# A change to a kernel

A Trainium2 kernel in Tile. Each change is traced through the code before it is run; then its result is given, and at the end why.

## The inputs

The reference program's inputs, by name, type and shape:

~~~text
L0_attn_x: float32 [4, 1024, 256]
L0_attn_Wqkvg: float32 [1024, 256]
L0_attn_bqkvg: float32 [1024]
L0_attn_wave_frequency: float32 [16]
L0_attn_wave_damping: float32 [16]
L0_attn_wave_phase: float32 [16]
L0_attn_field_coupling: float32 [16, 16]
L0_attn_Wout: float32 [256, 256]
L0_attn_bout: float32 [256]
L0_ffn_w_gate: float32 [704, 256]
L0_ffn_w_up: float32 [704, 256]
L0_ffn_w_down: float32 [256, 704]
L1_attn_w_qkv: float32 [256, 768]
L1_attn_w_out: float32 [256, 256]
L1_attn_b_out: float32 [256]
L1_ffn_Wr: float32 [256, 8]
L1_ffn_Wg: float32 [8, 256, 512]
L1_ffn_Wu: float32 [8, 256, 512]
L1_ffn_Wd: float32 [8, 512, 256]
L1_ffn_Sg: float32 [256, 512]
L1_ffn_Su: float32 [256, 512]
L1_ffn_Sd: float32 [512, 256]
~~~

## The kernel

This version passes the check below. Parts that the changes do not touch are left out, as marked.

~~~python
from contextlib import ExitStack
import concourse.bass as bass
import concourse.tile as tile
from concourse import mybir
from concourse.masks import make_identity
F32 = mybir.dt.float32
FR = mybir.dt.float32r
BF = mybir.dt.bfloat16
I32 = mybir.dt.int32
U32 = mybir.dt.uint32
AF = mybir.ActivationFunctionType
ALU = mybir.AluOpType
AX = mybir.AxisListType
PSUM = bass.MemoryType.PSUM
DRAM = bass.MemoryType.DRAM
P = 128
T = 4096
NB = 4
NS = 1024
D = 256
H = 16
HD = 16
G = 512
I = 704
NE = 8
ED = 512
TWO_PI = 6.283185307179586
PI = 3.141592653589793
def _split_2pi():
    import numpy as np
    c1 = np.float32(6.28125)
    c2 = np.float32(TWO_PI - 6.28125)
    c2 = np.frombuffer((np.frombuffer(c2.tobytes(), np.uint32) & np.uint32(0xFFFFF000)).tobytes(), np.float32)[0]
    c3 = np.float32(TWO_PI - float(c1) - float(c2))
    return float(c1), float(c2), float(c3)
class Net:
    def __init__(self, tc, ctx, a, out):
        self.tc, self.nc, self.a, self.out = tc, tc.nc, a, out
        self.ctx = ctx
        self.const = ctx.enter_context(tc.tile_pool(name="const", bufs=1))
        self.dram = ctx.enter_context(tc.tile_pool(name="dram", bufs=1, space=DRAM))
        self.ps = None
        self.n = 0
    def nm(self, s):
        self.n += 1
        return f"{s}_{self.n}"
    def mm(self, dt=F32):
        return self.ps.tile([P, 512], dt, tag="mm", name=self.nm("mm"))
    def mm3(self, out, wh, wl, xh, xl, first, last):
        nc = self.nc
        nc.tensor.matmul(out, wh, xh, start=first, stop=False)
        nc.tensor.matmul(out, wl, xh, start=False, stop=False)
        nc.tensor.matmul(out, wh, xl, start=False, stop=last)
    def split(self, hi, lo, src, he="act", le="dve"):
        nc = self.nc
        if he == "act":
            nc.scalar.activation(hi, src, AF.Copy)
        elif he == "dve":
            nc.vector.tensor_copy(hi, src)
        eng = nc.vector if le == "dve" else nc.gpsimd
        eng.tensor_tensor(lo, src, hi.bitcast(F32), ALU.subtract)
    def setup(self):
        nc = self.nc
        c = self.const
        self.ident = c.tile([P, P], F32, name="ident")
        make_identity(nc, self.ident)
        self.mhalf = c.tile([P, 8], F32, name="mhalf")
        nc.gpsimd.memset(self.mhalf, -0.5)
    def load_split(self, pool, ap, n, name, ring):
        nc = self.nc
        hi = pool.tile([P, 2, n], FR, name=name + "h")
        lo = pool.tile([P, 2, n], FR, name=name + "l")
        step = min(n, 512)
# ... lines 74 to 81 left out
    def layernorm(self, pool, xs, sums, n, dve=False):
        nc = self.nc
        t = lambda tag: pool.tile([P, n], F32, tag=tag, bufs=2, name=self.nm(tag))
        nm, ss, rs, nb = t("ln_nm"), t("ln_ss"), t("ln_rs"), t("ln_nb")
        nc.vector.tensor_scalar(nm, sums, -1.0 / D, None, ALU.mult)
        for j in range(n):
            jk = pool.tile([P, D], BF, tag="ln_jk", bufs=2, name=self.nm("ln_jk"))
            nc.scalar.activation(jk, xs[j], AF.Square, bias=nm[:, j : j + 1], accum_out=ss[:, j : j + 1])
        nc.vector.tensor_scalar(rs, ss, 1.0 / D, 1e-5, ALU.mult, ALU.add)
        if dve:
            rs = self.rsqrt(t, rs)
        else:
            nc.gpsimd.tensor_tensor(rs, rs, self.mhalf[:, :n], ALU.pow)
        nc.vector.tensor_tensor(nb, nm, rs, ALU.mult)
        for j in range(n):
            nc.scalar.activation(xs[j], xs[j], AF.Identity, bias=nb[:, j : j + 1], scale=rs[:, j : j + 1])
    def rsqrt(self, t, v):
        V = self.nc.vector
        y, h, q = t("rq_y"), t("rq_h"), t("rq_q")
        yi = y.bitcast(I32)
        V.tensor_scalar(yi, v.bitcast(I32), 1, None, ALU.logical_shift_right)
        V.tensor_scalar(yi, yi, -1.0, float(0x5F3759DF), ALU.mult, ALU.add)
        V.tensor_scalar(h, v, -0.5, None, ALU.mult)
        for _ in range(3):
            V.tensor_tensor(q, y, y, ALU.mult)
            V.tensor_tensor(q, q, h, ALU.mult)
            V.scalar_tensor_tensor(y, q, 1.5, y, ALU.add, ALU.mult)
        return y
    def resid(self, x, ps, sums, j, scale=1.0):
        self.nc.vector.scalar_tensor_tensor(x, ps, scale, x, ALU.mult, ALU.add, accum_out=sums[:, j : j + 1])
    def wave_tables(self, wp, wtp):
# ... lines 113 to 115 left out
        MAGIC = 1.5 * 2.0**23
        w = wtp
        if True:
            par = w.tile([P, 3], F32, name="par")
            nc.sync.dma_start(out=par, in_=a["wavepar"])
            ti = w.tile([P, 64], I32, name="ti")
            nc.gpsimd.iota(ti, pattern=[[1, 64]], base=0, channel_multiplier=64)
            nc.vector.tensor_scalar(ti, ti, 511, None, ALU.bitwise_and)
            tf = w.tile([P, 64], F32, name="tf")
            nc.vector.tensor_copy(tf, ti)
            om = par[:, 0:1]
            omh = w.tile([P, 1], F32, name="omh")
            oml = w.tile([P, 1], F32, name="oml")
            nc.vector.tensor_scalar(omh.bitcast(U32), om.bitcast(U32), 0xFFFFF000, None, ALU.bitwise_and)
            nc.vector.tensor_tensor(oml, om, omh, ALU.subtract)
            def t(name):
                return w.tile([P, 64], F32, name=name)
# ... lines 133 to 135 left out
            def rounded(dst, src):
                nc.vector.tensor_scalar(dst, src, 1.0 / TWO_PI, MAGIC, ALU.mult, ALU.add)
                nc.vector.tensor_scalar(dst, dst, MAGIC, None, ALU.subtract)
            def reduce2pi(dst, src):
                nc.vector.scalar_tensor_tensor(dst, n, -C1, src, ALU.mult, ALU.add)
                nc.vector.scalar_tensor_tensor(dst, n, -C2, dst, ALU.mult, ALU.add)
                nc.vector.scalar_tensor_tensor(dst, n, -C3, dst, ALU.mult, ALU.add)
# ... lines 143 to 156 left out
            scr = self.dram.tile([4, 16, 512], F32, name="tabs")
            for i, o in enumerate(outs):
                nc.sync.dma_start(out=scr[i].rearrange("h (j u) -> (h j) u", u=64), in_=o)
            for i, nm in enumerate(("cw", "sw", "cp", "sp")):
                for cc in range(2):
                    tb = wp.tile([P, 512], F32, name=f"tab_{nm}{cc}")
                    nc.sync.dma_start(out=tb, in_=scr[i, cc * 8 : cc * 8 + 8, None, :].broadcast_to([8, 16, 512]))
                    tabs[nm, cc] = tb
            ed = w.tile([P, 1], F32, name="ed")
            nc.scalar.activation(ed, par[:, 1:2], AF.Exp)
            nc.vector.tensor_scalar(ed, ed, 1.0, None, ALU.add)
            aq = w.tile([P, 1], F32, name="aq")
            nc.vector.reciprocal(aq, ed)
            lna = w.tile([P, 1], F32, name="lna")
# ... lines 171 to 175 left out
            sm = w.tile([P, 1], F32, name="sm")
            nc.vector.tensor_reduce(sm, ka, AX.X, ALU.add, apply_absolute_value=True)
            rsel = w.tile([P, 16], F32, name="rsel")
# ... lines 179 to 183 left out
            nrm = w.tile([16, 1], F32, name="nrm")
            nc.vector.tensor_scalar(nrm, pn[:16, :1], 1e-8, None, ALU.max)
            rn = w.tile([16, 1], F32, name="rn")
            nc.vector.reciprocal(rn, nrm)
            fc = w.tile([16, 16], F32, name="fc")
            nc.sync.dma_start(out=fc, in_=a["field_coupling"])
            mx = w.tile([16, 1], F32, name="mx")
            nc.vector.tensor_reduce(mx, fc, AX.X, ALU.max, negate=True)
            ef = w.tile([16, 16], F32, name="ef")
            es = w.tile([16, 1], F32, name="es")
            nc.scalar.activation(ef, fc, AF.Exp, bias=mx, accum_out=es)
            ei = w.tile([16, 1], F32, name="ei")
# ... lines 196 to 199 left out
            ct = w.tile([16, 16], F32, name="ct")
            nc.vector.tensor_scalar(ct, pt[:16, :16], rn, 0.5, ALU.mult, ALU.mult)
            esel = w.tile([16, 256], F32, name="esel")
# ... lines 203 to 205 left out
            dm = w.tile([P, 16], I32, name="dm")
            nc.gpsimd.iota(dm, pattern=[[-1, 16]], base=16, channel_multiplier=1)
            nc.vector.tensor_scalar(dm, dm, 15, None, ALU.bitwise_and)
            dmf = w.tile([P, 16], F32, name="dmf")
# ... lines 210 to 212 left out
            for kc in range(2):
                pm = self.mm()
                nc.tensor.matmul(pm[:, :16], esel[:, kc * P : (kc + 1) * P], ct, start=True, stop=True)
                m16 = w.tile([P, 16], F32, name=f"m16_{kc}")
                nc.vector.tensor_copy(m16, pm[:, :16])
                m = w.tile([P, 256], F32, name=f"m_{kc}")
# ... lines 219 to 224 left out
                mh = wp.tile([P, 256], FR, name=f"cmh{kc}")
                ml = wp.tile([P, 256], FR, name=f"cml{kc}")
# ... lines 227 to 229 left out
            dpar = w.tile([P, 2], F32, name="dpar")
            nc.sync.dma_start(out=dpar, in_=a["damp2"])
            self.av = wp.tile([P, 2], F32, name="av")
            e2 = w.tile([P, 2], F32, name="e2")
# ... lines 234 to 237 left out
    def attn0_setup(self, wp, wk):
        nc, a = self.nc, self.a
        self.bq = wp.tile([P, 8], F32, name="bq")
        nc.sync.dma_start(out=self.bq, in_=a["bq2"])
        self.wqh = wp.tile([P, 2, 1024], FR, name="wqh")
        self.wql = wp.tile([P, 2, 1024], FR, name="wql")
        self.woh = wp.tile([P, 2, 256], FR, name="woh")
        self.wol = wp.tile([P, 2, 256], FR, name="wol")
        self.bgh = wp.tile([P, 2], F32, name="bgh")
        nc.vector.tensor_scalar(self.bgh, self.bq[:, 6:8], 0.5, None, ALU.mult)
        self.bo = wp.tile([P, 256], F32, name="bo")
        wq = a["WqkvgT"].rearrange("(c p) m -> p c m", p=P)
        wo = a["WoutT"].rearrange("(c p) m -> p c m", p=P)
        def part(dh, dl, src):
            raw = wk.tile([P, 512], F32, tag="t", bufs=self.tb, name=self.nm("st"))
            v = raw.rearrange("p (c n) -> p c n", c=2)
            nc.sync.dma_start(out=v, in_=src)
            self.split(dh, dl, v)
        ps = [
            lambda cs=slice(m * 256, (m + 1) * 256): part(self.wqh[:, :, cs], self.wql[:, :, cs], wq[:, :, cs]) for m in (1, 2, 0, 3)
        ]
        def last():
            part(self.woh, self.wol, wo)
            nc.sync.dma_start(out=self.bo, in_=a["bout"].to_broadcast([P, 256]))
        return ps + [last]
    def attn0_load(self, b, blk, wk):
        nc, a = self.nc, self.a
        t0 = b * NS + blk * 512
        xh = wk.tile([P, 2, 512], FR, tag="xh", bufs=2, name=self.nm("xh"))
        xl = wk.tile([P, 2, 512], FR, tag="xl", bufs=2, name=self.nm("xl"))
        src = a["xT"][:, t0 : t0 + 512].rearrange("(c p) t -> p c t", p=P)
        for kc in range(2):
            xr = wk.tile([P, 512], F32, tag="t", bufs=self.tb, name=self.nm("xr"))
            nc.sync.dma_start(out=xr, in_=src[:, kc, :])
            self.split(xh[:, kc, :], xl[:, kc, :], xr, le="pool" if b or not blk else "dve")
        self.a0[b, blk] = (xh, xl)
    def attn0_units(self, b, wk, X):
        nc, a = self.nc, self.a
        tt = lambda n: wk.tile([P, 512], F32, tag="t", bufs=self.tb, name=self.nm(n))
# ... lines 277 to 279 left out
        def proj(m, blk):
            xh, xl = self.a0[b, blk]
            ps = self.mm()
            for kc in range(2):
                ms = slice(m * P, (m + 1) * P)
                self.mm3(ps, self.wqh[:, kc, ms], self.wql[:, kc, ms], xh[:, kc, :], xl[:, kc, :], kc == 0, kc == 1)
            return ps
        def elu1(m, blk):
            ps = proj(m, blk)
            e, r, f = tt("e"), tt("r"), tt("f")
            nc.scalar.activation(e, ps, AF.Exp, bias=self.bq[:, m : m + 1])
            nc.scalar.activation(r, ps, AF.Relu, bias=self.bq[:, m : m + 1])
            nc.vector.scalar_tensor_tensor(f, e, 1.0, r, ALU.min, ALU.add)
            return f
        def kv(c, blk):
# ... lines 295 to 298 left out
            if blk == 1:
                s = wk.tile([P, 1], F32, tag=f"sb{c}", name=self.nm("sb"))
# ... lines 301 to 319 left out
            ch = wk.tile([P, 512], FR, tag=f"ch{c}", bufs=1, name=self.nm("ch"))
            cl = wk.tile([P, 512], FR, tag=f"cl{c}", bufs=1, name=self.nm("cl"))
            self.split(ch, cl, cv)
            sb["h", c], sb["l", c] = ch, cl
        def gate(blk):
            for c in range(2):
                qf = elu1(c, blk)
                pg = proj(6 + c, blk)
                tg = tt("tg")
                nc.scalar.activation(tg, pg, AF.Tanh, bias=self.bgh[:, c : c + 1], scale=0.5)
                q = wk.tile([P, 512], F32, tag="qg", bufs=5, name=self.nm("qg"))
                nc.vector.scalar_tensor_tensor(q, tg, 1.0, qf, ALU.add, ALU.mult)
                qg[blk, c] = q
        def couple():
            for mc in range(2):
# ... lines 335 to 338 left out
                fc = wk.tile([P, 1], F32, tag=f"fc{mc}", name=self.nm("fc"))
# ... lines 340 to 343 left out
                new = lambda tag: wk.tile([P, 512], FR, tag=tag, bufs=self.ob, name=self.nm("oh"))
# ... lines 345 to 351 left out
        def load(half):
            t0 = b * NS + half * 512
            c0 = t0 // P
            ins = nc.sync.dma_start(out=X[:, c0 : c0 + 4, :], in_=a["xN"][t0 : t0 + 512, :].rearrange("(j p) d -> p j d", p=P))
            self.tc.keep_in_program_order(ins)
            x = X[:, c0 : c0 + 4, :]
            nc.gpsimd.tensor_tensor(x, x, self.bo[:, None, :].broadcast_to([P, 4, 256]), ALU.add)
        def outp(half):
            c0 = (b * NS + half * 512) // P
            res = []
            sums = wk.tile([P, 4], F32, tag="sums", bufs=2, name=self.nm("sums"))
# ... lines 363 to 384 left out
    def quant(self, pool, src, shape, tag, bufs=2, xn_eng="dve", out_eng="dve", m_eng="act"):
# ... lines 386 to 389 left out
        nb = n // 16
        v = lambda t: t.rearrange("p (b k) -> p b k", k=16)
        bc = lambda t: t[:, :, None].broadcast_to([P, nb, 16])
        am = pool.tile([P, nb], F32, tag="am" + tag, bufs=bufs, name=self.nm("am"))
        nc.vector.tensor_reduce(am, v(src), AX.X, ALU.max, apply_absolute_value=True)
        ns = pool.tile([P, nb], F32, tag="ns" + tag, bufs=bufs, name=self.nm("ns"))
        nc.vector.tensor_scalar(ns, am, -1.0 / 6.0, -1e-12, ALU.mult, ALU.min)
        r = pool.tile([P, nb], F32, tag="rr" + tag, bufs=bufs, name=self.nm("rr"))
        nc.vector.reciprocal(r, ns)
        mxn = 704 if tag == "h" else n
        xn = pool.tile([P, mxn], F32, tag="xn" + tag, bufs=bufs, name=self.nm("xn"))
# ... lines 401 to 404 left out
        else:
            r2 = pool.tile([P, nb], F32, tag="r2" + tag, bufs=bufs, name=self.nm("r2"))
            nc.gpsimd.tensor_scalar(r2, r, shrink, 1.0, ALU.mult, ALU.mult)
            nc.gpsimd.tensor_tensor(v(xn), v(src), bc(r2), ALU.mult)
        m = pool.tile([P, mxn], F32, tag="qm" + tag, bufs=bufs, name=self.nm("qm"))
# ... lines 410 to 423 left out
    def ffn_setup(self, wp, st):
        nc, a = self.nc, self.a
        self.c0n = self.const.tile([P, 1], F32, name="c0n")
        nc.gpsimd.memset(self.c0n, -1.5 * 2.0**22)
        self.wgh = wp.tile([P, 2, 2, 704], FR, name="wgh")
        self.wgl = wp.tile([P, 2, 2, 704], FR, name="wgl")
        self.wdh = wp.tile([P, 6, 256], FR, name="wdh")
        self.wdl = wp.tile([P, 6, 256], FR, name="wdl")
        nc.vector.memset(self.wdh[0:64, 5, :].bitcast(F32), 0.0)
        nc.vector.memset(self.wdl[0:64, 5, :].bitcast(F32), 0.0)
        def up(gi, nm, part):
            wt = st.tile([P, 704], F32, tag="h", bufs=2, name=self.nm("w"))
# ... lines 436 to 452 left out
        def down(rt):
            w = st.tile([P, 704], F32, tag="h", bufs=2, name=self.nm("wd"))
# ... lines 455 to 469 left out
    def ffn_units(self, blk, wk, X):
        nc = self.nc
        st = {}
        def f1(j):
            x = X[:, blk * 4 + j, :]
            xq = self.quant(wk, x, [256], "x", xn_eng="pool", out_eng="pool")
            pt = self.mm()
            for kc in range(2):
                nc.tensor.transpose(pt[:, kc * P : (kc + 1) * P], xq[:, kc * P : (kc + 1) * P], self.ident)
            xh = wk.tile([P, 256], FR, tag="fxh", name=self.nm("fxh"))
            xl = wk.tile([P, 256], FR, tag="fxl", name=self.nm("fxl"))
            self.split(xh, xl, pt[:, :256])
            st["x", j] = (xh, xl)
        def f2(j):
            xh, xl = st["x", j]
            h = wk.tile([P, 704], F32, tag="h", bufs=2, name=self.nm("h"))
            for hf in range(2):
                cs = slice(hf * 352, (hf + 1) * 352)
                gu = []
                for gi, tag in enumerate(("G", "U")):
                    pg = self.gu.tile([P, 512], F32, tag=tag, name=self.nm(tag))
# ... lines 491 to 501 left out
        def f3(j):
            st["h", j] = self.quant(wk, st["h", j], [704], "h", xn_eng=self.hxn, m_eng=self.hm)
        def f4(j):
            h = st["h", j]
            hh = wk.tile([P, 6, P], FR, tag="hh", name=self.nm("hh"))
            hl = wk.tile([P, 6, P], FR, tag="hl", name=self.nm("hl"))
# ... lines 508 to 521 left out
            if j == 0:
                st["s"] = wk.tile([P, 4], F32, tag="sums", bufs=2, name=self.nm("sums"))
# ... lines 524 to 527 left out
    def fuse(self, wp, st, name, lT, r, mcs):
        nc = self.nc
        hi = wp.tile([P, 2, 256], FR, name=name + "h")
        lo = wp.tile([P, 2, 256], FR, name=name + "l")
        for mc in range(2):
            ps = self.mm()
            for kc in range(2):
                nc.tensor.matmul(ps[:, :256], lT(kc, mc), r(kc), start=kc == 0, stop=kc == 1)
            self.split(hi[:, mc, :], lo[:, mc, :], ps[:, :256])
        return hi, lo
    def attn1_setup(self, wp):
        nc, a = self.nc, self.a
        with self.tc.tile_pool(name="l1st", bufs=1, side="right", reuse_waits="tile") as st:
            wq = st.tile([P, 4, 256], F32, name="l1wq")
            nc.sync.dma_start(out=wq, in_=a["wqkvT"][0:512, :].rearrange("(c p) i -> p c i", p=P))
            wo = st.tile([P, 2, 256], F32, name="l1wo")
            nc.sync.dma_start(out=wo, in_=a["wout1"].rearrange("(c p) i -> p c i", p=P))
            ms = lambda mc: slice(mc * P, (mc + 1) * P)
            self.Ah, self.Al = self.fuse(wp, st, "A", lambda kc, mc: wq[:, kc, ms(mc)], lambda kc: wq[:, 2 + kc, :], 2)
            self.Bh, self.Bl = self.fuse(wp, st, "B", lambda kc, mc: wq[:, 2 + kc, ms(mc)], lambda kc: wo[:, kc, :], 2)
            self.bo1 = wp.tile([P, 256], F32, name="bo1")
            nc.sync.dma_start(out=self.bo1, in_=a["bout1"].to_broadcast([P, 256]))
            mf = st.tile([P, 256], F32, name="maskf")
            nc.gpsimd.memset(mf, 0.0)
            nc.gpsimd.affine_select(out=mf, in_=mf, pattern=[[-1, 256]], compare_op=ALU.is_ge, fill=-3.0e38, base=128, channel_multiplier=1)
            self.mask = wp.tile([P, 256], FR, name="mask")
            nc.vector.tensor_copy(self.mask, mf)
            self.identr = wp.tile([P, P], FR, name="identr")
            nc.vector.tensor_copy(self.identr, self.ident)
    def attn1_units(self, b, q, wk, X):
        nc = self.nc
        st = self.a1
        c0 = b * 8 + q * 4
        def prep():
            xh = wk.tile([P, 2, 640], FR, tag="x2h", bufs=2, name=self.nm("x2h"))
            xl = wk.tile([P, 2, 640], FR, tag="x2l", bufs=2, name=self.nm("x2l"))
            if q == 0:
                nc.gpsimd.memset(xh[:, :, 0:P].bitcast(F32), 0.0)
                nc.gpsimd.memset(xl[:, :, 0:P].bitcast(F32), 0.0)
            else:
                nc.gpsimd.tensor_copy(xh[:, :, 0:P], st["xh"][:, :, 512:640].bitcast(F32))
                nc.gpsimd.tensor_copy(xl[:, :, 0:P], st["xl"][:, :, 512:640].bitcast(F32))
            st["xh"], st["xl"] = xh, xl
            for kc in range(2):
                pt = self.mm()
                for j in range(4):
                    nc.tensor.transpose(pt[:, j * P : (j + 1) * P], X[:, c0 + j, kc * P : (kc + 1) * P], self.ident)
                self.split(xh[:, kc, P:640], xl[:, kc, P:640], pt)
            xb = X[:, c0 : c0 + 4, :]
            nc.gpsimd.tensor_tensor(xb, xb, self.bo1[:, None, :].broadcast_to([P, 4, 256]), ALU.add)
            yh = wk.tile([P, 2, 512], FR, tag="yh", bufs=1, name=self.nm("yh"))
            yl = wk.tile([P, 2, 512], FR, tag="yl", bufs=1, name=self.nm("yl"))
            for mc in range(2):
                py = self.mm()
                ms = slice(mc * P, (mc + 1) * P)
                for kc in range(2):
                    self.mm3(py, self.Ah[:, kc, ms], self.Al[:, kc, ms], xh[:, kc, P:640], xl[:, kc, P:640], kc == 0, kc == 1)
                self.split(yh[:, mc, :], yl[:, mc, :], py)
            st["y"] = (yh, yl)
        def sim(j):
            w = q * 4 + j
            xh, xl = st["xh"], st["xl"]
            yh, yl = st["y"]
            tk = slice(P + j * P, P + (j + 1) * P)
            pz = self.mm()
            o = pz[:, :256]
            for kc in range(2):
                nc.tensor.matmul(o, xh[:, kc, tk], self.Bh[:, kc, :], start=kc == 0, stop=False)
                nc.tensor.matmul(o, xh[:, kc, tk], self.Bl[:, kc, :], start=False, stop=False)
                nc.tensor.matmul(o, xl[:, kc, tk], self.Bh[:, kc, :], start=False, stop=kc == 1)
            zh = wk.tile([P, 256], FR, tag="zh", bufs=3, name=self.nm("zh"))
            zl = wk.tile([P, 256], FR, tag="zl", bufs=3, name=self.nm("zl"))
            self.split(zh, zl, o)
            st["z", w] = (zh, zl)
            psim = self.mm()
            s = psim[:, :256]
            ks = slice(j * P, (j + 2) * P)
            js = slice(j * P, (j + 1) * P)
            nc.tensor.matmul(s, self.identr, self.mask, start=True, stop=False)
            for kc in range(2):
                self.mm3(s, yh[:, kc, js], yl[:, kc, js], xh[:, kc, ks], xl[:, kc, ks], False, kc == 1)
            mx = wk.tile([P, 1], F32, tag="mx", bufs=3, name=self.nm("mx"))
            nc.vector.tensor_reduce(mx, s, AX.X, ALU.max)
            nm = wk.tile([P, 1], F32, tag="nmx", bufs=3, name=self.nm("nmx"))
            nc.vector.tensor_scalar(nm, mx, -1.0 / 16.0, None, ALU.mult)
            pe = wk.tile([P, 256], F32, tag="pe", name=self.nm("pe"))
            sm = wk.tile([P, 1], F32, tag="sm", bufs=3, name=self.nm("sm"))
            nc.scalar.activation(pe, s, AF.Exp, bias=nm, scale=1.0 / 16.0, accum_out=sm)
            ri = wk.tile([P, 1], F32, tag="ri", bufs=3, name=self.nm("ri"))
            nc.vector.reciprocal(ri, sm)
            st["p", w] = (pe, ri)
        def pv(j):
            w = q * 4 + j
            pe, ri = st["p", w]
            ppt = self.mm()
            kcs = [1] if w == 0 else [0, 1]
            for kc in kcs:
                nc.tensor.transpose(ppt[:, kc * P : (kc + 1) * P], pe[:, kc * P : (kc + 1) * P], self.ident)
            k0 = kcs[0] * P
            ph = wk.tile([P, 256], FR, tag="ph", name=self.nm("ph"))
            pl = wk.tile([P, 256], FR, tag="pl", name=self.nm("pl"))
            self.split(ph[:, k0:], pl[:, k0:], ppt[:, k0:256])
            po = self.mm()
            o = po[:, :256]
            for kc in kcs:
                ks = slice(kc * P, (kc + 1) * P)
                z_h, z_l = st["z", w - 1 + kc]
                nc.tensor.matmul(o, ph[:, ks], z_h, start=kc == kcs[0], stop=False)
                nc.tensor.matmul(o, ph[:, ks], z_l, start=False, stop=False)
                nc.tensor.matmul(o, pl[:, ks], z_h, start=False, stop=kc == 1)
            x = X[:, c0 + j, :]
            if j == 0:
                st["s"] = wk.tile([P, 4], F32, tag="sums1", bufs=2, name=self.nm("sums1"))
            self.resid(x, o, st["s"], j, ri)
            if j == 3:
                self.layernorm(wk, [X[:, c0 + k, :] for k in range(4)], st["s"], 4)
                nc.sync.dma_start(
                    out=self.x3d[c0 * P : (c0 + 4) * P, :].rearrange("(j p) d -> p j d", p=P), in_=X[:, c0 : c0 + 4, :]
                )
        return [
            [prep, lambda: sim(0)],
            [lambda: sim(1), lambda: pv(0)],
            [lambda: sim(2), lambda: pv(1)],
            [lambda: sim(3), lambda: pv(2), lambda: pv(3)],
        ]
    def moe_scratch(self):
        self.x3d = self.dram.tile([T, D], F32, name="x3d")
    def split_weights(self, wp, raw, tag):
        def part(i):
            cs = slice(i * 1024, (i + 1) * 1024)
            eh = wp.tile([P, 1024], FR, tag=f"{tag}h{i}", name=self.nm("eh"))
            el = wp.tile([P, 1024], FR, tag=f"{tag}l{i}", name=self.nm("el"))
            self.split(eh, el, raw[:, cs], le=self.wle[i])
            return eh, el
        return [lambda i=i: part(i) for i in range(3)]
    def load_weights(self, raw, g, u, d):
        for i, w in enumerate((g, u, d)):
            self.nc.sync.dma_start(
                out=raw[:, i * 1024 : (i + 1) * 1024].rearrange("p (c n) -> p c n", c=2 if i < 2 else 4),
                in_=w.rearrange("(c p) n -> p c n", p=P),
            )
    def shared_weights(self, wp, st):
        raw = st.tile([P, 3072], F32, name="shraw")
        self.load_weights(raw, self.a["Sg"], self.a["Su"], self.a["Sd"])
        self.sw = [u() for u in self.split_weights(wp, raw, "sw")]
    def router_setup(self, wp, st):
        nc, a = self.nc, self.a
        wr = st.tile([P, 2, 8], F32, name="wr")
        nc.sync.dma_start(out=wr, in_=a["Wr"].rearrange("(c p) e -> p c e", p=P))
        self.wrh = wp.tile([P, 2, 8], FR, name="wrh")
        self.wrl = wp.tile([P, 2, 8], FR, name="wrl")
        self.split(self.wrh, self.wrl, wr)
    def xt(self, wk, src):
        nc = self.nc
        xh = wk.tile([P, 2, 256], FR, tag="rxh", name=self.nm("rxh"))
        xl = wk.tile([P, 2, 256], FR, tag="rxl", name=self.nm("rxl"))
        pt = self.mm()
        for kc in range(2):
            for s in range(2):
                o = (kc * 2 + s) * P
                nc.tensor.transpose(pt[:, o : o + P], src(s)[:, kc * P : (kc + 1) * P], self.ident)
        v = pt.rearrange("p (c n) -> p c n", c=2)
        self.split(xh, xl, v)
        return xh, xl
    def router(self, xh, xl, L, tile):
        nc = self.nc
        pr = self.mm()
        for s in range(2):
            o = pr[:, s * 8 : (s + 1) * 8]
            ts = slice(s * P, (s + 1) * P)
            for kc in range(2):
                self.mm3(o, xh[:, kc, ts], xl[:, kc, ts], self.wrh[:, kc, :], self.wrl[:, kc, :], kc == 0, kc == 1)
        nc.vector.tensor_copy(L[:, tile * 2 : tile * 2 + 2, :], pr[:, :16].rearrange("p (c e) -> p c e", e=8))
    def expert(self, wk, w, x, emit):
        nc = self.nc
        st = {}
        def up(mp):
            xh, xl = x()
            if mp == 0:
                st["hh"] = wk.tile([P, 4, 256], FR, tag="rhh", name=self.nm("rhh"))
                st["hl"] = wk.tile([P, 4, 256], FR, tag="rhl", name=self.nm("rhl"))
            pg, pu = self.mm(), self.mm()
            for wi, ps in enumerate((pg, pu)):
                eh, el = w()[wi]
                for i in range(2):
                    m = mp * 2 + i
                    o = ps[:, i * 256 : (i + 1) * 256]
                    for kc in range(2):
                        ws = slice(kc * 512 + m * P, kc * 512 + (m + 1) * P)
                        self.mm3(o, eh[:, ws], el[:, ws], xh[:, kc, :], xl[:, kc, :], kc == 0, kc == 1)
            sg = wk.tile([P, 512], F32, tag="rsg", name=self.nm("sg"))
            nc.scalar.activation(sg, pg, AF.Silu)
            nc.vector.tensor_tensor(sg, sg, pu, ALU.mult)
            v = sg.rearrange("p (c n) -> p c n", c=2)
            self.split(st["hh"][:, mp * 2 : mp * 2 + 2, :], st["hl"][:, mp * 2 : mp * 2 + 2, :], v)
        def down():
            eh, el = w()[2]
            hh, hl = st["hh"], st["hl"]
            po = self.mm()
            for s in range(2):
                js = slice(s * P, (s + 1) * P)
                o = po[:, s * 256 : (s + 1) * 256]
                for k in range(4):
                    ws = slice(k * 256, (k + 1) * 256)
                    self.mm3(o, hh[:, k, js], hl[:, k, js], eh[:, ws], el[:, ws], k == 0, k == 3)
            emit(po.rearrange("p (s d) -> p s d", s=2))
        return [lambda: up(0), lambda: up(1), down]
    def shared_units(self, wk, X, tile, L=None):
        st = {}
        c0 = tile * 2
        def first():
            st["x"] = self.xt(wk, lambda s: X[:, c0 + s, :])
            if L is not None:
                self.router(*st["x"], L, tile)
        def emit(o):
            x = X[:, c0 : c0 + 2, :]
            self.nc.vector.tensor_tensor(x, o, x, ALU.add)
        return [[], [first]] + self.expert(wk, lambda: self.sw, lambda: st["x"], emit)
    def flat(self, us, full):
        return us[1] + (us[2:] if full else [])
    def pipeline(self, seq, ld):
        n = len(seq)
        def load(i):
            if i < n:
                for u in seq[i][0]:
                    u()
        def prep(i):
            if i >= n:
                return []
            p = seq[i][1]
            return p() if callable(p) else p
        for i in range(ld):
            load(i)
        for u in prep(0):
            u()
        for i in range(-1, n):
            load(i + 1 + ld)
            ps = prep(i + 2)
            for u in ps[:2]:
                u()
            if i + 1 < n:
                seq[i + 1][2]()
            for u in ps[2:3]:
                u()
            if i >= 0:
                seq[i][4]()
            if i + 1 < n:
                seq[i + 1][3]()
            for u in ps[3:]:
                u()
    def routing(self, rp, L, S):
        nc, tc = self.nc, self.tc
        V = nc.vector
# ... lines 781 to 785 left out
        def t(shape, dt=F32):
            n[0] += 1
            return rp.tile(shape, dt, name=f"rt{n[0]}")
# ... lines 789 to 818 left out
        mx = t([P, 32])
# ... lines 820 to 823 left out
        sm = t([P, 32])
# ... lines 825 to 844 left out
        self.wt = self.const.tile([P, 2, 32], F32, name="wt12")
        for k in range(2):
            V.tensor_tensor(self.wt[:, k, :], m[k], dn, ALU.mult)
        O = t([P, 8, 32])
# ... lines 849 to 859 left out
        MG = 1.5 * 2.0**23
# ... lines 861 to 878 left out
        self.eid = self.const.tile([1, ntl], I32, name="eid")
        V.tensor_copy(self.eid, ef)
        self.six = self.const.tile([P, 2, 32], I32, name="six")
        pm = self.mm()
        po = pm[:, : 2 * nq].rearrange("p (f q) -> p f q", f=2)
        for k in range(2):
# ... lines 885 to 894 left out
            CH = 4
            for c0 in range(0, 32, CH):
                cs = slice(c0, c0 + CH)
                J = rp.tile([P, CH, P], BF, tag="J", bufs=2, name=self.nm("J"))
                R = rp.tile([P, CH, 2, nq], BF, tag="R", bufs=2, name=self.nm("R"))
# ... lines 900 to 912 left out
        self.gix = self.const.tile([P, nq], I32, name="gix")
        V.tensor_copy(self.gix, fa)
        self.Ys = self.dram.tile([ntl * S, D], F32, name="Ys")
    def routed_units(self, wk, ew, gk, i):
        nc, a = self.nc, self.a
        st = {}
        def load():
            v = nc.sync.value_load(self.eid[0:1, i : i + 1], min_val=0, max_val=NE - 1)
            raw = ew.tile([P, 3072], F32, tag="raw", name=self.nm("raw"))
            self.load_weights(raw, *(a[n][bass.ds(v, 1)].rearrange("o k n -> (o k) n") for n in ("Wg", "Wu", "Wd")))
            st["raw"] = raw
            g = gk.tile([P, 2, 256], F32, tag="rg", bufs=3, name=self.nm("rg"))
            for s in range(2):
                q = i * 2 + s
                nc.gpsimd.indirect_dma_start(
                    out=g[:, s, :], out_offset=None, in_=self.x3d, in_offset=bass.IndirectOffsetOnAxis(ap=self.gix[:, q : q + 1], axis=0)
                )
            st["g"] = g
        def prep():
            ps = self.split_weights(ew, st["raw"], "e")
            st["w"] = []
            def x():
                st["x"] = self.xt(wk, lambda s: st["g"][:, s, :])
            return [x] + [lambda i=i: st["w"].append(ps[i]()) for i in range(3)]
        def emit(o):
            y = gk.tile([P, 2, 256], F32, tag="ry", bufs=3, name=self.nm("ry"))
            nc.scalar.activation(y, o, AF.Copy)
            nc.sync.dma_start(out=self.Ys[i * 256 : (i + 1) * 256, :].rearrange("(s p) d -> p s d", p=P), in_=y)
        return [[load], prep] + self.expert(wk, lambda: st["w"], lambda: st["x"], emit)
    def combine_units(self, gk, X, blk):
        nc = self.nc
        ys = {}
        def gather():
            for j in range(4):
                for k in range(2):
                    c = blk * 4 + j
                    y = gk.tile([P, 256], F32, tag="cy", bufs=self.cyb, name=self.nm("cy"))
                    nc.gpsimd.indirect_dma_start(
                        out=y, out_offset=None, in_=self.Ys, in_offset=bass.IndirectOffsetOnAxis(ap=self.six[:, k, c : c + 1], axis=0)
                    )
                    ys[j, k] = y
        def fin():
            res = []
            sums = gk.tile([P, 4], F32, tag="csums", bufs=2, name=self.nm("csums"))
            for j in range(4):
                c = blk * 4 + j
                x = X[:, c, :]
                nc.vector.scalar_tensor_tensor(x, ys[j, 0], self.wt[:, 0, c : c + 1], x, ALU.mult, ALU.add)
                self.resid(x, ys[j, 1], sums, j, self.wt[:, 1, c : c + 1])
                res.append(x)
            self.layernorm(gk, res, sums, 4, True)
            nc.sync.dma_start(
                out=self.out[blk * 512 : (blk + 1) * 512, :].rearrange("(j p) d -> p j d", p=P), in_=X[:, blk * 4 : blk * 4 + 4, :]
            )
        return gather, fin
def net_kernel(tc, a, out, nb=2, pre=2, lagf=10, laga=0, lags=5, tb=9, ob=2, cyb=16, ldist=2, hxn="pool", hm="act", sxn="dve", sout="pool", wle=("dve", "dve", "dve")):
    S = 256
    with ExitStack() as ctx:
        net = Net(tc, ctx, a, out)
        net.hxn, net.hm, net.sxn, net.sout, net.wle = hxn, hm, sxn, sout, wle
        net.tb, net.ob, net.cyb = tb, ob, cyb
        net.setup()
        net.moe_scratch()
        net.a1, net.a0 = {}, {}
        pool = lambda st, name, bufs=1, **k: st.enter_context(tc.tile_pool(name=name, bufs=bufs, reuse_waits="tile", **k))
        X = net.const.tile([P, 32, 256], F32, name="X")
        L = net.const.tile([P, 32, 8], F32, name="L")
        with ExitStack() as ab:
            net.ps = pool(ab, "psA", 6, space=PSUM)
            net.gu = pool(ab, "gu", 1, space=PSUM)
            ph = ExitStack()
            aw = pool(ph, "aw", 1, side="right")
            ak = pool(ph, "ak", 2, side="right")
# ... lines 986 to 1002 left out
            def ffn(t):
                for d in (3, 2, 1, 0):
                    i = t - lagf - d
                    if 0 <= i < 32:
                        fu[i][d]()
            for t in range(2, 32):
# ... lines 1009 to 1011 left out
                if 3 <= t < 3 + len(fs):
                    fs[t - 3]()
            ph.close()
            sw = pool(ctx, "sw", 1, side="right")
            sk = pool(ctx, "sk", 2, side="right")
            with ExitStack() as ph:
                bw = pool(ph, "bw", 1, side="right")
                net.attn1_setup(bw)
                with tc.tile_pool(name="shst", bufs=1, side="right", reuse_waits="tile") as shst:
                    net.router_setup(bw, shst)
                    net.shared_weights(sw, shst)
                bk = pool(ph, "bk", 2, side="right")
                n1 = [u for b in range(NB) for q in range(2) for u in net.attn1_units(b, q, bk, X)]
                for t in range(32, 32 + 40):
                    ffn(t)
                    i = t - 32 - laga
                    if 0 <= i < 32:
                        for u in n1[i]:
                            u()
                    i = t - 32 - laga - lags
                    if 0 <= i < 32 and i % 2 == 0:
                        for u in net.flat(net.shared_units(sk, X, i // 2, L), i // 4 < nb):
                            u()
            ph.close()
        with ExitStack() as ph:
            net.ps = pool(ph, "psC", 8, space=PSUM)
            ew = pool(ph, "ew", 2)
            gk = pool(ph, "gk", 2)
            with tc.tile_pool(name="rp", bufs=1, side="right", reuse_waits="tile") as rp:
                net.routing(rp, L, S)
            n = net.ntl
            sh = lambda tile: net.shared_units(sk, X, tile)
            seq = [sh(tile) for tile in range(2 * nb, 2 * (nb + pre))]
            seq += [net.routed_units(sk, ew, gk, i) for i in range(n)]
            done = {len(seq) - 1: "gather"}
            cu = [net.combine_units(gk, X, blk) for blk in range(8)]
            for tile in range(2 * (nb + pre), 16):
                seq.append(sh(tile))
            net.pipeline(seq, ldist)
            for blk in range(8):
                cu[blk][0]()
                cu[blk][1]()
_IN_ORDER = [
# ... lines 1055 to 1088 left out
def kernel(**inputs):
# ... lines 1090 to 1094 left out
    for name in _IN_ORDER:
        arr = lay[name]
        arrays[f"in_{name}_dram"] = arr
        a[name] = nc.dram_tensor(f"in_{name}_dram", arr.shape, mybir.dt.from_np(arr.dtype), kind="ExternalInput").ap()
    out = nc.dram_tensor("out_0_dram", (T, D), F32, kind="ExternalOutput").ap()
# ... lines 1100 to 1104 left out
~~~

## The check

Each version is built for the chip and then run in the instruction-level simulator with its race detector on. The run must end, and the outputs must be finite and agree with the reference within bounds. A version can fail by a data race, a semaphore race, a deadlock, NaN or inf, wrong values, a read of memory that it has not written, or a refusal by the build. The simulator fills memory that was never written with NaN and refuses most reads of bytes that still belong to an earlier tile. Tile gives a tile its slot at its first write; tiles of one tag take their slots in the order in which the code first writes them, while other ready work may be reordered; a deadlock over slots is found when the kernel is built. The race detector takes semaphore waits and drains, with what follows from them, as order. Queue order serves between TensorE's matmuls and transposes, except in the row-tile case below; on another engine it does not order a compute instruction's write after an earlier compute instruction's read, whatever the distance. It also counts as data races, when nothing orders them, two engines on one PSUM bank and 32-partition quadrant, reads included; two matmuls from different row tiles of one tiling mode into one bank and quadrant; and two Pool instructions in which different Q7 cores both read or both write the same 16 partitions, the cores being counted from each operand's start partition. A wait on an engine's compute instruction covers its earlier compute instructions. Most reads of SBUF or PSUM bytes last written under another tensor's name are refused, padding included.

## Change 1, to the kernel above

~~~diff
--- before.py
+++ after.py
@@ -554,20 +554,21 @@
             nc.vector.tensor_copy(self.mask, mf)
             self.identr = wp.tile([P, P], FR, name="identr")
             nc.vector.tensor_copy(self.identr, self.ident)
-    def attn1_units(self, b, q, wk, X):
-        nc = self.nc
-        st = self.a1
-        c0 = b * 8 + q * 4
-        def prep():
+    def attn1_steps(self, g0, g1, wk, X):
+        nc = self.nc
+        st = {}
+        nb = self.ab
+        def prep(g):
+            c0 = g * 4
             xh = wk.tile([P, 2, 640], FR, tag="x2h", bufs=2, name=self.nm("x2h"))
             xl = wk.tile([P, 2, 640], FR, tag="x2l", bufs=2, name=self.nm("x2l"))
-            if q == 0:
+            if g % 2 == 0:
                 nc.gpsimd.memset(xh[:, :, 0:P].bitcast(F32), 0.0)
                 nc.gpsimd.memset(xl[:, :, 0:P].bitcast(F32), 0.0)
             else:
-                nc.gpsimd.tensor_copy(xh[:, :, 0:P], st["xh"][:, :, 512:640].bitcast(F32))
-                nc.gpsimd.tensor_copy(xl[:, :, 0:P], st["xl"][:, :, 512:640].bitcast(F32))
-            st["xh"], st["xl"] = xh, xl
+                ph, pl, _, _ = st["x", g - 1]
+                nc.gpsimd.tensor_copy(xh[:, :, 0:P], ph[:, :, 512:640].bitcast(F32))
+                nc.gpsimd.tensor_copy(xl[:, :, 0:P], pl[:, :, 512:640].bitcast(F32))
             for kc in range(2):
                 pt = self.mm()
                 for j in range(4):
@@ -575,28 +576,25 @@
                 self.split(xh[:, kc, P:640], xl[:, kc, P:640], pt)
             xb = X[:, c0 : c0 + 4, :]
             nc.gpsimd.tensor_tensor(xb, xb, self.bo1[:, None, :].broadcast_to([P, 4, 256]), ALU.add)
-            yh = wk.tile([P, 2, 512], FR, tag="yh", bufs=1, name=self.nm("yh"))
-            yl = wk.tile([P, 2, 512], FR, tag="yl", bufs=1, name=self.nm("yl"))
+            yh = wk.tile([P, 2, 512], FR, tag="yh", bufs=self.yb, name=self.nm("yh"))
+            yl = wk.tile([P, 2, 512], FR, tag="yl", bufs=self.yb, name=self.nm("yl"))
             for mc in range(2):
                 py = self.mm()
                 ms = slice(mc * P, (mc + 1) * P)
                 for kc in range(2):
                     self.mm3(py, self.Ah[:, kc, ms], self.Al[:, kc, ms], xh[:, kc, P:640], xl[:, kc, P:640], kc == 0, kc == 1)
                 self.split(yh[:, mc, :], yl[:, mc, :], py)
-            st["y"] = (yh, yl)
-        def sim(j):
-            w = q * 4 + j
-            xh, xl = st["xh"], st["xl"]
-            yh, yl = st["y"]
+            st["x", g] = (xh, xl, yh, yl)
+        def sim(w):
+            j = w % 4
+            xh, xl, yh, yl = st["x", w // 4]
             tk = slice(P + j * P, P + (j + 1) * P)
             pz = self.mm()
             o = pz[:, :256]
             for kc in range(2):
-                nc.tensor.matmul(o, xh[:, kc, tk], self.Bh[:, kc, :], start=kc == 0, stop=False)
-                nc.tensor.matmul(o, xh[:, kc, tk], self.Bl[:, kc, :], start=False, stop=False)
-                nc.tensor.matmul(o, xl[:, kc, tk], self.Bh[:, kc, :], start=False, stop=kc == 1)
-            zh = wk.tile([P, 256], FR, tag="zh", bufs=3, name=self.nm("zh"))
-            zl = wk.tile([P, 256], FR, tag="zl", bufs=3, name=self.nm("zl"))
+                self.mm3(o, xh[:, kc, tk], xl[:, kc, tk], self.Bh[:, kc, :], self.Bl[:, kc, :], kc == 0, kc == 1)
+            zh = wk.tile([P, 256], FR, tag="zh", bufs=nb + 2, name=self.nm("zh"))
+            zl = wk.tile([P, 256], FR, tag="zl", bufs=nb + 2, name=self.nm("zl"))
             self.split(zh, zl, o)
             st["z", w] = (zh, zl)
             psim = self.mm()
@@ -606,21 +604,21 @@
             nc.tensor.matmul(s, self.identr, self.mask, start=True, stop=False)
             for kc in range(2):
                 self.mm3(s, yh[:, kc, js], yl[:, kc, js], xh[:, kc, ks], xl[:, kc, ks], False, kc == 1)
-            mx = wk.tile([P, 1], F32, tag="mx", bufs=3, name=self.nm("mx"))
+            mx = wk.tile([P, 1], F32, tag="mx", bufs=nb, name=self.nm("mx"))
             nc.vector.tensor_reduce(mx, s, AX.X, ALU.max)
-            nm = wk.tile([P, 1], F32, tag="nmx", bufs=3, name=self.nm("nmx"))
+            nm = wk.tile([P, 1], F32, tag="nmx", bufs=nb, name=self.nm("nmx"))
             nc.vector.tensor_scalar(nm, mx, -1.0 / 16.0, None, ALU.mult)
-            pe = wk.tile([P, 256], F32, tag="pe", name=self.nm("pe"))
-            sm = wk.tile([P, 1], F32, tag="sm", bufs=3, name=self.nm("sm"))
+            pe = wk.tile([P, 256], F32, tag="pe", bufs=nb, name=self.nm("pe"))
+            sm = wk.tile([P, 1], F32, tag="sm", bufs=nb, name=self.nm("sm"))
             nc.scalar.activation(pe, s, AF.Exp, bias=nm, scale=1.0 / 16.0, accum_out=sm)
-            ri = wk.tile([P, 1], F32, tag="ri", bufs=3, name=self.nm("ri"))
+            ri = wk.tile([P, 1], F32, tag="ri", bufs=nb, name=self.nm("ri"))
             nc.vector.reciprocal(ri, sm)
             st["p", w] = (pe, ri)
-        def pv(j):
-            w = q * 4 + j
+        def pv(w):
+            g, j = w // 4, w % 4
             pe, ri = st["p", w]
             ppt = self.mm()
-            kcs = [1] if w == 0 else [0, 1]
+            kcs = [1] if w % 8 == 0 else [0, 1]
             for kc in kcs:
                 nc.tensor.transpose(ppt[:, kc * P : (kc + 1) * P], pe[:, kc * P : (kc + 1) * P], self.ident)
             k0 = kcs[0] * P
@@ -632,24 +630,32 @@
             for kc in kcs:
                 ks = slice(kc * P, (kc + 1) * P)
                 z_h, z_l = st["z", w - 1 + kc]
-                nc.tensor.matmul(o, ph[:, ks], z_h, start=kc == kcs[0], stop=False)
-                nc.tensor.matmul(o, ph[:, ks], z_l, start=False, stop=False)
-                nc.tensor.matmul(o, pl[:, ks], z_h, start=False, stop=kc == 1)
-            x = X[:, c0 + j, :]
+                self.mm3(o, ph[:, ks], pl[:, ks], z_h, z_l, kc == kcs[0], kc == 1)
+            x = X[:, w, :]
             if j == 0:
                 st["s"] = wk.tile([P, 4], F32, tag="sums1", bufs=2, name=self.nm("sums1"))
             self.resid(x, o, st["s"], j, ri)
             if j == 3:
-                self.layernorm(wk, [X[:, c0 + k, :] for k in range(4)], st["s"], 4)
+                c0 = g * 4
+                self.layernorm(wk, [X[:, c0 + k, :] for k in range(4)], st["s"], 4, self.l1)
                 nc.sync.dma_start(
                     out=self.x3d[c0 * P : (c0 + 4) * P, :].rearrange("(j p) d -> p j d", p=P), in_=X[:, c0 : c0 + 4, :]
                 )
-        return [
-            [prep, lambda: sim(0)],
-            [lambda: sim(1), lambda: pv(0)],
-            [lambda: sim(2), lambda: pv(1)],
-            [lambda: sim(3), lambda: pv(2), lambda: pv(3)],
-        ]
+        def step(s):
+            us = []
+            if s < 0:
+                return [lambda: prep(g0)]
+            g = g0 + (s + self.pl) // 4
+            if (s + self.pl) % 4 == 0 and g0 < g < g1:
+                us.append(lambda: prep(g))
+            w = g0 * 4 + s
+            if w < g1 * 4:
+                us.append(lambda: sim(w))
+            v = w - self.vl
+            if g0 * 4 <= v < g1 * 4:
+                us.append(lambda: pv(v))
+            return us
+        return [step(s) for s in range(-1, (g1 - g0) * 4 + self.vl)]
     def moe_scratch(self):
         self.x3d = self.dram.tile([T, D], F32, name="x3d")
     def split_weights(self, wp, raw, tag):
@@ -674,9 +680,10 @@
         nc, a = self.nc, self.a
         wr = st.tile([P, 2, 8], F32, name="wr")
         nc.sync.dma_start(out=wr, in_=a["Wr"].rearrange("(c p) e -> p c e", p=P))
-        self.wrh = wp.tile([P, 2, 8], FR, name="wrh")
-        self.wrl = wp.tile([P, 2, 8], FR, name="wrl")
-        self.split(self.wrh, self.wrl, wr)
+        self.wr = wp.tile([P, 2, 16], FR, name="wr16")
+        self.split(self.wr[:, :, 0:8], self.wr[:, :, 8:16], wr)
+        self.wsel = wp.tile([16, 8], F32, name="wsel")
+        nc.vector.tensor_tensor(self.wsel, self.ident[0:16, 0:8], self.ident[0:16, 8:16], ALU.add)
     def xt(self, wk, src):
         nc = self.nc
         xh = wk.tile([P, 2, 256], FR, tag="rxh", name=self.nm("rxh"))
@@ -689,15 +696,18 @@
         v = pt.rearrange("p (c n) -> p c n", c=2)
         self.split(xh, xl, v)
         return xh, xl
-    def router(self, xh, xl, L, tile):
+    def router(self, wk, xh, xl, L, tile):
         nc = self.nc
         pr = self.mm()
+        for kc in range(2):
+            nc.tensor.matmul(pr[:16, :256], self.wr[:, kc, :], xh[:, kc, :], start=kc == 0, stop=False)
+            nc.tensor.matmul(pr[:16, :256], self.wr[:, kc, :], xl[:, kc, :], start=False, stop=kc == 1)
+        lg = wk.tile([16, 256], F32, tag="lg", bufs=1, name=self.nm("lg"))
+        nc.vector.tensor_copy(lg, pr[:16, :256])
+        pt = self.mm()
         for s in range(2):
-            o = pr[:, s * 8 : (s + 1) * 8]
-            ts = slice(s * P, (s + 1) * P)
-            for kc in range(2):
-                self.mm3(o, xh[:, kc, ts], xl[:, kc, ts], self.wrh[:, kc, :], self.wrl[:, kc, :], kc == 0, kc == 1)
-        nc.vector.tensor_copy(L[:, tile * 2 : tile * 2 + 2, :], pr[:, :16].rearrange("p (c e) -> p c e", e=8))
+            nc.tensor.matmul(pt[:, s * 8 : (s + 1) * 8], lg[:, s * P : (s + 1) * P], self.wsel, start=True, stop=True)
+        nc.vector.tensor_copy(L[:, tile * 2 : tile * 2 + 2, :], pt[:, :16].rearrange("p (c e) -> p c e", e=8))
     def expert(self, wk, w, x, emit):
         nc = self.nc
         st = {}
@@ -738,7 +748,7 @@
         def first():
             st["x"] = self.xt(wk, lambda s: X[:, c0 + s, :])
             if L is not None:
-                self.router(*st["x"], L, tile)
+                self.router(wk, *st["x"], L, tile)
         def emit(o):
             x = X[:, c0 : c0 + 2, :]
             self.nc.vector.tensor_tensor(x, o, x, ALU.add)
@@ -965,18 +975,19 @@
                 out=self.out[blk * 512 : (blk + 1) * 512, :].rearrange("(j p) d -> p j d", p=P), in_=X[:, blk * 4 : blk * 4 + 4, :]
             )
         return gather, fin
-def net_kernel(tc, a, out, nb=2, pre=2, lagf=10, laga=0, lags=5, tb=9, ob=2, cyb=16, ldist=2, hxn="pool", hm="act", sxn="dve", sout="pool", wle=("dve", "dve", "dve")):
+def net_kernel(tc, a, out, nb1=2, nb2=4, pre=2, hold=0, fi=4, b1p=(1, 3, 1, 1), b2p=(2, 4, 2, 2), l1=False, lagf=10, laga=0, lags=6, tb=9, ob=2, cyb=16, ldist=2, hxn="pool", hm="act", sxn="dve", sout="pool", wle=("dve", "dve", "dve")):
     S = 256
     with ExitStack() as ctx:
         net = Net(tc, ctx, a, out)
         net.hxn, net.hm, net.sxn, net.sout, net.wle = hxn, hm, sxn, sout, wle
-        net.tb, net.ob, net.cyb = tb, ob, cyb
+        net.tb, net.ob, net.cyb, net.l1 = tb, ob, cyb, l1
         net.setup()
         net.moe_scratch()
         net.a1, net.a0 = {}, {}
         pool = lambda st, name, bufs=1, **k: st.enter_context(tc.tile_pool(name=name, bufs=bufs, reuse_waits="tile", **k))
         X = net.const.tile([P, 32, 256], F32, name="X")
         L = net.const.tile([P, 32, 8], F32, name="L")
+        b2 = ExitStack()
         with ExitStack() as ab:
             net.ps = pool(ab, "psA", 6, space=PSUM)
             net.gu = pool(ab, "gu", 1, space=PSUM)
@@ -1014,25 +1025,44 @@
             ph.close()
             sw = pool(ctx, "sw", 1, side="right")
             sk = pool(ctx, "sk", 2, side="right")
+            bw = pool(b2, "bw", 1, side="right")
+            net.attn1_setup(bw)
+            with tc.tile_pool(name="shst", bufs=1, side="right", reuse_waits="tile") as shst:
+                net.router_setup(bw, shst)
+                net.shared_weights(sw, shst)
+            net.yb, net.ab, net.vl, net.pl = b1p
             with ExitStack() as ph:
-                bw = pool(ph, "bw", 1, side="right")
-                net.attn1_setup(bw)
-                with tc.tile_pool(name="shst", bufs=1, side="right", reuse_waits="tile") as shst:
-                    net.router_setup(bw, shst)
-                    net.shared_weights(sw, shst)
-                bk = pool(ph, "bk", 2, side="right")
-                n1 = [u for b in range(NB) for q in range(2) for u in net.attn1_units(b, q, bk, X)]
-                for t in range(32, 32 + 40):
+                bk = pool(ph, "bk1", 2, side="right")
+                n1 = net.attn1_steps(0, 4, bk, X)
+                for t in range(32, 32 + max(35 + lagf - 32, laga + len(n1))):
                     ffn(t)
                     i = t - 32 - laga
-                    if 0 <= i < 32:
+                    if 0 <= i < len(n1):
                         for u in n1[i]:
                             u()
-                    i = t - 32 - laga - lags
-                    if 0 <= i < 32 and i % 2 == 0:
-                        for u in net.flat(net.shared_units(sk, X, i // 2, L), i // 4 < nb):
+                    i -= lags
+                    if 0 <= i and i % 2 == 0 and i // 2 < 8 - hold:
+                        for u in net.flat(net.shared_units(sk, X, i // 2, L), i // 2 < nb1):
                             u()
-            ph.close()
+        with b2:
+            net.ps = pool(b2, "psB", 8, space=PSUM)
+            net.yb, net.ab, net.vl, net.pl = b2p
+            bk = pool(b2, "bk2", 2, side="right")
+            n1 = net.attn1_steps(4, 8, bk, X)
+            nxt = 8 - hold
+            free = list(range(nb1, nb1 + nb2))
+            for i in range(32):
+                if i < len(n1):
+                    for u in n1[i]:
+                        u()
+                if i % 2 == 0 and nxt < 16 and (nxt < 8 or i >= (nxt - 8) * 2 + lags):
+                    for u in net.flat(net.shared_units(sk, X, nxt, L), False):
+                        u()
+                    nxt += 1
+                if i % fi == fi - 1 and free and free[0] < nxt:
+                    for u in net.flat(net.shared_units(sk, X, free.pop(0)), True):
+                        u()
+            assert nxt == 16 and not free
         with ExitStack() as ph:
             net.ps = pool(ph, "psC", 8, space=PSUM)
             ew = pool(ph, "ew", 2)
@@ -1041,11 +1071,11 @@
                 net.routing(rp, L, S)
             n = net.ntl
             sh = lambda tile: net.shared_units(sk, X, tile)
-            seq = [sh(tile) for tile in range(2 * nb, 2 * (nb + pre))]
+            seq = [sh(tile) for tile in range(nb1 + nb2, nb1 + nb2 + pre)]
             seq += [net.routed_units(sk, ew, gk, i) for i in range(n)]
             done = {len(seq) - 1: "gather"}
             cu = [net.combine_units(gk, X, blk) for blk in range(8)]
-            for tile in range(2 * (nb + pre), 16):
+            for tile in range(nb1 + nb2 + pre, 16):
                 seq.append(sh(tile))
             net.pipeline(seq, ldist)
             for blk in range(8):
~~~

### Trace

**Step 1. Hunks in order.**
- `attn1_units` becomes `attn1_steps(g0, g1, wk, X)`. State is keyed by group or window, and `yh`/`yl` get `bufs=self.yb`. `zh`/`zl` get `nb + 2`, and `mx`, `nmx`, `pe`, `sm`, `ri` get `nb`.
- The hand-written matmul triples in `sim` and `pv` become `mm3` calls. The returned lists come from `step(s)`.
- `router_setup` makes `wr` [P,2,16] and `wsel` [16,8]. `router` takes `wk`, uses a new `lg` tile in tag "lg", and uses two "mm" banks.
- `net_kernel` gets new parameters, with `lags=6`. The pool `bw` moves to the stack `b2`. The phase-1 loop covers groups 0..3. A new phase 2 covers groups 4..7 with `psB` (8 banks).
- The `seq` ranges become `nb1 + nb2`, `nb1 + nb2 + pre` and so on.

**Step 2. Do the closures in `step` bind correctly?**
Each `step(s)` call has its own `g`, `w`, `v`, so the lambdas keep their values. `self.pl` and `self.vl` are set before `attn1_steps` is called. For `b1p=(1, 3, 1, 1)`, `range(-1, 16 + 1)` gives 18 steps:
- s=-1 is `prep(0)`.
- s=0 is `sim(0)`.
- s=3 is `prep(1)`, `sim(3)`, `pv(2)`.
- s=16 is `pv(15)` alone, because `w < g1 * 4` fails at 16.

For `b2p`, `range(-1, 18)` gives 19 steps, inside the 32 trips of phase 2.

**Step 3. Can `yb=1` with `pl=1` deadlock?**
At s=3, `prep(1)` writes a new `yh` while `sim(3)`, later in the code, still reads the old one from `st["x", 0]`. The new tile gets its slot at its first write, which waits for the readers of `sim(3)`. `sim(3)` needs `pz` and `psim` in tag "mm", which come after the two `py` tiles. Those two hold banks while their split waits, and `psA` has 6, so `pz` and `psim` still get theirs. `zh` has 5 slots and `pe` has 3; window 3 needs `pe` of window 0, freed by `pv(0)` at s=1. Nothing in `sim(3)` depends on the new `yh`, so the cycle does not form. In phase 2, `yb=2` covers the overlap directly.

**Step 4. Are the x and z slots and the window edges right?**
`prep(2)` at s=7 takes the `x2h` slot of group 0. That group's last readers are `sim(3)` and the tail copy of `prep(1)`, both earlier in the code. `pv(w)` reads z of `w - 1` and `w`; with `vl=2` at most four are live against six slots. `w % 8 == 0` reproduces the old first window of a batch, and `g % 2 == 0` reproduces `q == 0`. `X[:, w, :]` equals the old `c0 + j`. These agree.

**Step 5. Do the `mm3` arguments keep the products?**
For z: xh·Bh, xl·Bh, xh·Bl, the same three in another order, with `stop` on the last. For `pv`: ph·z_h, pl·z_h, ph·z_l. `start` falls only on the first of each group, as the Trainium skill's PSUM page requires for an accumulation chain.

**Step 6. Is the new router legal and right?**
`self.split(self.wr[:, :, 0:8], self.wr[:, :, 8:16], wr)` writes all 16 columns. `pr[:16, :256]` sums both halves against `xh` and `xl`, and VectorE moves it to `lg`. `wsel[r, e]` is 1 for r=e and r=e+8, so the second matmul adds the hi and lo logits. Its contraction is over 16 partitions, and both operands are F32 in SBUF. The two `start=True` matmuls into `pt` are each complete alone in disjoint columns, so clearing the bits of the other does no harm. `L[:, tile * 2 : tile * 2 + 2, :]` is written for the given tile only.

**Step 7. Does every tile reach the router in phase 1?**
The loop is `for t in range(32, 32 + max(35 + lagf - 32, laga + len(n1)))`. With `lagf=10`, `laga=0`, `len(n1)=18`, that is max(13, 18) = 18, so t runs 32..49 and i runs 0..17. The FFN's last index 31 with d=3 falls at t=44, inside.

Then `i -= lags` with 6 gives -6..11. The condition `0 <= i and i % 2 == 0 and i // 2 < 8 - hold` fires at:
- i=0 (t=38): tile 0, full.
- i=2 (t=40): tile 1, full.
- i=4, 6, 8: tiles 2, 3, 4, router only.
- i=10 (t=48): tile 5, router only.
- i=11 (t=49): odd, nothing.

Tile 6 would need i=12, t=50, and tile 7 t=52. Neither trip exists, because the bound leaves out `lags`.

**Step 8. Does phase 2 pick up tiles 6 and 7?**
It begins with `nxt = 8 - hold`, which is 8. The router is called only for `nxt`: tile 8 at i=6, tile 9 at i=8, up to tile 15 at i=20. `free` is [2, 3, 4, 5], popped at i=3, 7, 11, 15, with `L` left None. `assert nxt == 16 and not free` therefore holds and does not notice the gap. In phase 3, `seq` starts with `sh(tile)` for 6 and 7, again without `L`, and that comes after `net.routing(rp, L, S)`.

**Step 9. Who writes L[:, 12:16, :]?**
The only printed writer of `L` is the last line of `router`, reached only through `shared_units` with `L`. Tiles 6 and 7 would write columns 12..15, and they never call it. `L` is made in `net.const` as `L = net.const.tile([P, 32, 8], F32, name="L")`, with no memset. The lines of `routing` that read `L` are left out, but it is passed whole and the printed shapes `[P, 32]` and `[P, 2, 32]` cover all 32 columns. The 512 token rows of tiles 6 and 7 must have logits there. The old loop ran 40 trips with `lags=5`, so i reached 34 and all 16 tiles were routed.

**Step 10. Remaining places.**
Shared tile timing against attention holds: tile 4 runs at trip 14, and group 2's last `pv(11)` is at trip 13. In phase 2, tile 8 at i=6 follows `pv(19)` of the same trip, issued earlier in that trip. The pools `sw`, `sk`, `bw`, `bk2` nest in order on the right side, and `psA` and `gu` close before `psB` opens. The SBUF total cannot be formed, since FFN pool lines are left out; `zh`/`zl` growth is a few KiB.

**Step 11. Weighing.**
Slots, PSUM and operands close. One fault is certain on every schedule: routing reads four columns of `L` that no instruction wrote. The memory holds the simulator's NaN fill, so the failure could also be named by its NaN, but the read of unwritten bytes comes first. The forecast is a read of never-written memory at the start of routing.

Verdict before the run: it reads memory that it has not written, or goes out of bounds (chance of passing: 4 in 100).

### Result

The version read memory that it had not written, or went out of bounds.

~~~text
RuntimeError: Attempt to read data for sbuf tensor L_69 (id: 9) accessed memory that's partially uninitialized
~~~

## Trying a fix

Steps 7 and 9 found this: the message's `L_69`, partially uninitialized, is `L`, lacking tiles 6 and 7 because 18 trips are too few. A repair can supply trips up to i=20 before `lags` is subtracted; the bound is the line at fault, and phase 2 starts at tile 8.

~~~diff
--- before.py
+++ after.py
@@ -1035,5 +1035,5 @@
                 bk = pool(ph, "bk1", 2, side="right")
                 n1 = net.attn1_steps(0, 4, bk, X)
-                for t in range(32, 32 + max(35 + lagf - 32, laga + len(n1))):
+                for t in range(32, 32 + max(35 + lagf - 32, laga + len(n1), laga + lags + 2 * (8 - hold) - 1)):
                     ffn(t)
                     i = t - 32 - laga
~~~

The bound becomes max(13, 18, 21) = 21, so tile 6 runs at trip 18 and tile 7 at trip 20, both after `pv(15)` at trip 17. All 32 columns of `L` are then written before `routing`. The guards on `n1` and `ffn` make the added trips otherwise empty, and no tile size changes. The remaining risk is a fault after routing, in phase 3 or in the values, which the first failure hid; nothing printed points to one. Chance of passing: 85 in 100.

The patched version passed the check.

The run confirms that three more trips fill the unwritten columns and that the added work passes; it says nothing of a chip, on which the patched version was not run. The patch cures the fault: the logits of tiles 6 and 7 are now computed. Nothing of the change is given up. The other loop that the change adds, phase 2's, does not have the slip: its 32 trips hold the 19 attention steps, and `assert nxt == 16 and not free` guards its shared tiles.

## Why change 1 failed

The deciding rule is the check's: bytes must be written before they are read. Before the change, 40 trips with `lags=5` carried the shared index to 34, past the 30 that tile 15 needs, so every tile was routed. A chip would be harmed too (inferred, not run): the 512 tokens of tiles 6 and 7 would be routed by leftover SBUF bytes, if `routing`, whose reads of `L` are left out, uses every column as its printed shapes suggest.

The trace in hindsight. Steps 7 to 9 decided it, and they hold. Step 9 rested partly on left-out lines for how `routing` reads `L`; the message confirms that a read of `L` meets unwritten bytes, but it names no instruction, so step 11's place for it, the start of routing, stays likely only. Step 10 could not form the SBUF total; the failing version already ran in the simulator, so the build had found space and no slot deadlock, as step 3 argued. The patched version's pass settles, for the check, the doubts about matmul order, the new router and the window slots. No second fault showed.

To carry over. When a loop's fixed trip count becomes a maximum over the stages' lengths, check that the maximum is at least each delayed stage's lag plus its own length. Then list which tiles each later phase takes over, since `assert nxt == 16 and not free` started from 8 and could not see the missing ones.
